# A change to a kernel

A Trainium2 kernel in raw Bass. Each change is traced through the code before it is run; then its result is given, and at the end why.

## The inputs

From the reference program:

~~~python
kernel_name = 'mk_seq_postln_d1_jaxref_r8_7f67aa'
~~~

The reference program's inputs, by name, type and shape:

~~~text
L0_attn_X: float32 [1, 1024, 256]
L0_attn_W_in: float32 [768, 256]
L0_attn_b_in: float32 [768]
L0_attn_W_out: float32 [256, 256]
L0_attn_b_out: float32 [256]
L0_ffn_gate_w: float32 [256, 8]
L0_ffn_fc1_w: float32 [8, 256, 256]
L0_ffn_fc1_b: float32 [8, 256]
L0_ffn_fc2_w: float32 [8, 256, 256]
L0_ffn_fc2_b: float32 [8, 256]
L0_ffn_alpha: float32 [8]
~~~

## The kernel

This version passes the check below. Parts that the changes do not touch are left out, as marked.

~~~python
from contextlib import ExitStack
import numpy as np
import concourse.bass as bass
from concourse import mybir
ALU = mybir.AluOpType
PE, DVE, SP = mybir.EngineType.PE, mybir.EngineType.DVE, mybir.EngineType.SP
BF16 = mybir.dt.bfloat16
I32 = mybir.dt.int32
ACT = mybir.ActivationFunctionType
AX_X = mybir.AxisListType.X
F32 = mybir.dt.float32
F32R = mybir.dt.float32r
P = 128
ROPE_THETA = 10000.0
LN_EPS = 1e-5
NORM_FLOOR = 1e-12
SLOT_TILES = 14
STEPS = 21
W1_SLOTS = 4
ROUTED = 7
DENSE_BEHIND = 2
POOL_DENSE = 3
GATHERED_FIRST = 5
OUT_LOW = 32
HOT_GROUPS = ((0, 8), (8, 14))
MASKED = -3.0e38
WARM_LOADS = 11
def layer_kernel(nc, x_tok, x_t, w_kv_t, w_q_t, w_out_t, b_rows, b_out, rope_tok, rope_t,
                 columns, tables, expert_w, fc2_b, out, x1_rows, pair_rows):
    _, T, D = x_tok.shape
    S = T * P
    KD = D // P
    E = expert_w.shape[0]
    ROT = 2 * rope_tok.shape[-1]
    HALF = rope_tok.shape[-1]
    NH = S // 512
    TPH = T // NH
    TS = SLOT_TILES
    RT = ROUTED
    FIRST_ROUTED = T - RT
    assert (D, KD, NH, E, T) == (256, 2, 2, 8, 8)
    with ExitStack() as ctx:
        def sb(name, shape, dt=F32):
            return ctx.enter_context(nc.sbuf_tensor(name, shape, dt))
        def sem(name):
            return ctx.enter_context(nc.semaphore(name))
        ps = ctx.enter_context(nc.psum_tensor("ps", [P, 8, 512], F32))
        early = sb("early", [P, 4 * S])
        xT = early[:, 0:KD * S].rearrange("p (k s) -> p k s", k=KD)
        wkv = sb("wkv", [P, KD, 2 * D])
# ... lines 51 to 67 left out
        def table(n):
            at[0] += n
            return tab[:, at[0] - n:at[0]]
# ... lines 71 to 91 left out
        qT = sb("qT", [P, S])
# ... lines 93 to 95 left out
        acc = sb("acc", [P, T, D])
# ... lines 97 to 99 left out
        stats = sb("stats", [P, T, 6])
        mv = sb("mv", [P, T, 2])
        sd = sb("sd", [P, T])
        table_unused = sb("table_unused", [P, 2])
        rstd = sb("rstd", [P, T])
        shift = sb("shift", [P, T])
        ident = sb("ident", [P, P])
# ... lines 107 to 111 left out
        which = sb("which", [P, 2, T])
# ... lines 113 to 123 left out
        base = sb("base", [P, E], BF16)
# ... lines 125 to 141 left out
        w_parts = sb("w_parts", [P, 3, 2 * RT], BF16)
        step_w = sb("step_w", [P, 3, STEPS, 2 * RT], BF16)
        scatter_i = sb("scatter_i", [P, TS], I32)
        gather_i = sb("gather_i", [P, TS], I32)
        choice_i = sb("choice_i", [P, TS], I32)
        first = sb("first", [P, TS])
        passed = sb("passed", [P, STEPS, E - 1])
        eps_s = sb("eps_s", [P, STEPS])
        w_off = sb("w_off", [P, STEPS], I32)
        e_no = sb("e_no", [P, STEPS], I32)
        b_off = sb("b_off", [P, STEPS], I32)
        y_off = sb("y_off", [P, STEPS], I32)
        step_at = sb("step_at", [P, STEPS])
# ... lines 155 to 157 left out
        g0 = sb("g0", [P, 2, KD, P])
        y0 = sb("y0", [P, 2, D])
        g = sb("g", [P, 2, KD, P])
        w1_now = rT[:].rearrange("p a (b k d) -> p (a b) k d", b=W1_SLOTS // 2, k=KD)
        x1T = early[:, 0:KD * S].rearrange("p (t k c) -> p t k c", t=T, k=KD)
        xs = early
        y_acc = kv[:].rearrange("p t d -> p (t d)")
        def g_flat(half_no):
            return (gT_hi, gT_lo)[half_no][:].bitcast(F32).rearrange("p k s -> p (k s)")
        def xg(i):
            return g_flat(i // 8)[:, (i % 8) * D:(i % 8 + 1) * D]
        def pair(t, k):
            return g_flat(t // 4)[:, (t % 4) * 2 * D + k * D:(t % 4) * 2 * D + (k + 1) * D]
        l_wq, l_wout, l_brow, l_rtok, l_rT, l_cols, l_b2, l_b2_all, l_x, l_bo = (
# ... lines 172 to 175 left out
        l_pair = [sem(f"l_pair{t}") for t in range(T)]
        stored, x1_stored, scattered = sem("stored"), sem("x1_stored"), sem("scattered")
# ... lines 178 to 182 left out
        q_mm, q_raw_ok, qab_ok, q_other_ok, q_rot_ok, q_sum1_ok, q_hi_ok, q_rot_lo0_ok, q_rot_lo1_ok, q_pass_lo_ok = (
            sem(n) for n in "q_mm q_raw_ok qab_ok q_other_ok q_rot_ok q_sum1_ok q_hi_ok q_rot_lo0_ok q_rot_lo1_ok q_pass_lo_ok".split())
# ... lines 185 to 188 left out
            sem(n) for n in "ident0 ident_ok const_ok all_ones_ok earlier_ok".split())
        lg_mm, route, gap_ok, th_ok, wt_ok, alp_sel_ok, alp_of_ok, chosen_ok, base_ok, pos_mm, keys_ok, tile_id_ok, hot_ok, inv_mm, idx_ok, scatter_ok, w_parts_ok, step_w_ok, w_mm, first_ok, w_off_ok, y_off_ok, w_side, b_off_ok, w_step_ok, e_no_ok = (
            sem(n) for n in "lg_mm route gap_ok th_ok wt_ok alp_sel_ok alp_of_ok chosen_ok base_ok pos_mm keys_ok tile_id_ok hot_ok inv_mm idx_ok scatter_ok w_parts_ok step_w_ok w_mm first_ok w_off_ok y_off_ok w_side b_off_ok w_step_ok e_no_ok".split())
        xs_mm, xs_ok, fc1_mm, g_ok, fc2_mm, acc0_ok, y_read, y_ok = (
            sem(n) for n in "xs_mm xs_ok fc1_mm g_ok fc2_mm acc0_ok y_read y_ok".split())
        w1_in = [sem(f"w1_in{i}") for i in range(W1_SLOTS)]
        x0T_ok, comb0_ok, comb0T_mm, comb0T_ok, d_fc1_mm, d_g_ok, d_fc2_mm, d_y_ok, d_sum_ok, d_add_ok, pool_sum_ok = (
            sem(n) for n in "x0T_ok comb0_ok comb0T_mm comb0T_ok d_fc1_mm d_g_ok d_fc2_mm d_y_ok d_sum_ok d_add_ok pool_sum_ok".split())
        sum2_ok, stats2_ok, mv2_ok, sd2_ok, rstd2_ok, shift2_ok, out_ok, out_dve_ok = (
            sem(n) for n in "sum2_ok stats2_ok mv2_ok sd2_ok rstd2_ok shift2_ok out_ok out_dve_ok".split())
        def raw(part):
            return part.bitcast(F32)
        def half(n):
            return slice(n * 512, (n + 1) * 512)
        def tile(t):
            return slice(t * P, (t + 1) * P)
        POOL_ROTATES = ((0, 2), (2, 4), (4, 6), (6, 8))
        def pairs(ap):
            return ap.rearrange("p t (c i) -> p t c i", c=2)
        def rotary_product(t0, t1, part, c):
            tiles = slice(t0, t1)
            return (pairs((rot_a, rot_b)[part][:, tiles, :])[:, :, c, :],
                    pairs(kv[:, tiles, 0:ROT])[:, :, c if part == 0 else 1 - c, :], rtok[:, part, tiles, :])
        def rotary_sum(t0, t1, c):
            tiles = slice(t0, t1)
            return (pairs(kv[:, tiles, 0:ROT])[:, :, c, :], pairs(rot_a[:, tiles, :])[:, :, c, :],
                    pairs(rot_b[:, tiles, :])[:, :, c, :])
        EVEN, ODD = slice(0, HALF), slice(HALF, ROT)
        Q_BANK = ((4, 5), (0, 1))
        X1T_BANK = (2, 3, 0, 2, 3, 0, 2, 3)
        LG_BANK, POS_BANK, INV_BANK = 1, 4, 1
        COMB_BANK = 2
        INV_AT, W_AT = 128, 256
        W_BANK = INV_BANK
        def x1T_before(t):
            return (t + 1) // 2, t // 2
        def loaded(engine, row, most, reason, s0=0, s1=STEPS):
            _, values = nc.values_load_multi_w_load_instructions(row[0:1, s0:s1], engines=[engine], min_val=0, max_val=most,
                                                                 skip_runtime_bounds_check_because=reason)
            return list(values)
        XS_BANK, H_BANK, Y_BANK = (0, 2), (3, 6), (5, 7)
        POOL_SUMS = (2, 4, 6)
        DENSE_AHEAD = E - DENSE_BEHIND
        def dense_expert(n):
            return n if n < DENSE_AHEAD else E + DENSE_AHEAD - n
        DENSE_LAST = (E - 1, E - 2)
        def two(bank, i):
            return ps[:, bank[i % 2], 0:D]
        block = ctx.enter_context(nc.Block())
        @block.sync
        def _(sp):
            def load_x_t(c):
                part = slice(c * 256, (c + 1) * 256)
                sp.dma_start(xT[:, :, part], x_t[:, :, part]).then_inc(l_xT[c], 16)
            sp.dma_start(wkv[:, 0, :], w_kv_t[:, 0, :]).then_inc(l_wkv[0], 16)
            load_x_t(0)
            sp.dma_start(wkv[:, 1, :], w_kv_t[:, 1, :]).then_inc(l_wkv[1], 16)
            load_x_t(1)
            sp.dma_start(bkv[:], b_rows.partition_broadcast(P)).then_inc(l_brow, 16)
            load_x_t(2)
            load_x_t(3)
            sp.dma_start(bo[:], b_out).then_inc(l_bo, 16)
            sp.dma_start(rtok[:], rope_tok).then_inc(l_rtok, 16)
            sp.dma_start(wq[:], w_q_t).then_inc(l_wq, 16)
            sp.dma_start(acc[:], x_tok).then_inc(l_x, 16)
            sp.dma_start(cols[:], columns).then_inc(l_cols, 16)
            sp.dma_start(rT[:], rope_t).then_inc(l_rT, 16)
            sp.dma_start(wout[:], w_out_t).then_inc(l_wout, 16)
            sp.dma_start(b2[:], fc2_b).then_inc(l_b2, 16)
            sp.dma_start(b2_all[:], fc2_b.rearrange("e d -> (e d)").partition_broadcast(P)).then_inc(l_b2_all, 16)
            sp.dma_start(tab[:], tables).then_inc(l_tab, 16)
            for e in range(E):
                sp.dma_start(wres[:, :, e, :], expert_w[e]).then_inc(l_exp, 16)
            for j in range(T // 2):
                if j < T // 2 - 1:
                    sp.wait_ge(x1_ok, 2 * j + 2)
                else:
                    sp.wait_ge(x1_last_ok, 2)
                sp.dma_start(x1_rows.rearrange("(p t) d -> p t d", t=T)[:, 2 * j:2 * j + 2, :],
                             x1[:, 2 * j:2 * j + 2, :]).then_inc(x1_stored, 16)
            sp.wait_ge(e_no_ok, 1)
            experts = loaded(SP, e_no, E - 1, "counts of E - 1 comparisons", 0, W1_SLOTS)
            for s in range(STEPS):
                if s == W1_SLOTS:
                    experts += loaded(SP, e_no, E - 1, "counts of E - 1 comparisons", W1_SLOTS, STEPS)
                if s >= W1_SLOTS:
                    sp.wait_ge(fc1_mm, s - W1_SLOTS + 1)
                sp.dma_start(w1_now[:, s % W1_SLOTS, :, :],
                             expert_w[bass.ds(experts[s], 1), :, 0:KD, :].rearrange("e p k d -> p (e k) d"))\
                  .then_inc(w1_in[s % W1_SLOTS], 16)
            sp.wait_ge(scattered, 16 * TS)
            for t in range(FIRST_ROUTED, T):
                sp.dma_start(g_flat(t // 4)[:, (t % 4) * 2 * D:(t % 4 + 1) * 2 * D],
                             pair_rows.rearrange("(p t k) d -> p (t k d)", t=T, k=2)
                             [:, t * 2 * D:(t + 1) * 2 * D]).then_inc(l_pair[t], 16)
            for j in range(T // 2):
                if j < T // 2 - 1:
                    sp.wait_ge(out_ok, 2 * j + 2)
                else:
                    sp.wait_ge(out_dve_ok, 2)
                sp.dma_start(out[2 * j * P:(2 * j + 2) * P, :].rearrange("(t p) d -> p t d", p=P),
                             z[:, 2 * j:2 * j + 2, :]).then_inc(stored, 16)
            sp.wait_ge(stored, 16 * (T // 2))
        @block.gpsimd
        def _(pool):
            g_ = nc.gpsimd
            g_.memset(raw(ones[:]), 1.0).then_inc(ones_ok, 1)
            g_.memset(ident[:], 0.0).then_inc(ident0, 1)
            g_.memset(eps[:], LN_EPS).then_inc(const_ok, 1)
            g_.memset(all_ones[:], 1.0).then_inc(all_ones_ok, 1)
            g_.memset(chosen[:, RT, :], 0.0).then_inc(all_ones_ok, 1)
            g_.iota(lane_key[:], pattern=[[1, P], [0, HOT_GROUPS[0][1]]], base=0, channel_multiplier=0,
                    allow_small_or_imprecise_dtypes=True).then_inc(keys_ok, 1)
            g_.iota(tile_key[:], pattern=[[P, TS], [0, 2 * RT]], base=0, channel_multiplier=0,
                    allow_small_or_imprecise_dtypes=True).then_inc(keys_ok, 1)
            g_.iota(step_key[:], pattern=[[1, STEPS], [0, 2 * RT]], base=-E, channel_multiplier=0,
                    allow_small_or_imprecise_dtypes=True).then_inc(keys_ok, 1)
            g_.iota(ids[:, 0, :], pattern=[[0, 2 * RT]], base=0, channel_multiplier=2 * T,
                    allow_small_or_imprecise_dtypes=True).then_inc(keys_ok, 1)
            g_.iota(ids[:, 1, :].rearrange("p (k t) -> p k t", k=2), pattern=[[1, 2], [2, RT]], base=2 * FIRST_ROUTED,
                    channel_multiplier=0, allow_small_or_imprecise_dtypes=True).then_inc(keys_ok, 1)
            g_.iota(step_at[:], pattern=[[D, STEPS]], base=0, channel_multiplier=0,
                    allow_small_or_imprecise_dtypes=True).then_inc(keys_ok, 1)
            pool.wait_ge(all_ones_ok, 1)
            g_.affine_select(out=earlier[:], in_=all_ones[:], compare_op=ALU.is_gt, fill=0.0, base=0,
                            pattern=[[1, P]], channel_multiplier=-1).then_inc(earlier_ok, 1)
            pool.wait_ge(ident0, 1)
            g_.affine_select(out=ident[:], in_=ident[:], compare_op=ALU.not_equal, fill=1.0, base=0,
                            pattern=[[-1, P]], channel_multiplier=1).then_inc(ident_ok, 1)
            pool.wait_ge(l_bo, 16)
            g_.tensor_copy(bo_parts[:], bo[:]).then_inc(bo_hi_ok, 1)
# ... lines 320 to 336 left out
            pool.wait_ge(q_raw_ok, 1)
            g_.tensor_tensor(qb[EVEN, 1, :], qT[ODD, half(1)], rT[ODD, 1, half(1)], ALU.mult).then_inc(q_other_ok, 1)
            pool.wait_ge(q_other_ok, 1)
            pool.wait_ge(qab_ok, 5)
            g_.tensor_tensor(qT[:, half(1)], qa[:, 1, :], qb[:, 1, :], ALU.add).then_inc(q_sum1_ok, 1)
            pool.wait_ge(q_hi_ok, 4)
            g_.tensor_tensor(gT_lo[:, 0, half(1)], qT[:, half(1)], raw(gT_hi[:, 0, half(1)]),
                            ALU.subtract).then_inc(q_rot_lo1_ok, 1)
            def gather(i):
                g_.indirect_dma_start(out=xg(i), out_offset=None, in_=x1_rows[:, :],
                                      in_offset=bass.IndirectOffsetOnAxis(ap=gather_i[:, i:i + 1], axis=0))\
                  .then_inc(x_in[i], 16)
            def scatter(i):
                pool.wait_ge(y_ok, i + E)
                g_.indirect_dma_start(out=pair_rows[:, :],
                                      out_offset=bass.IndirectOffsetOnAxis(ap=scatter_i[:, i:i + 1], axis=0),
                                      in_=y_acc[:, i * D:(i + 1) * D], in_offset=None)\
                  .then_inc(scattered, 16)
            def dense_add(n):
                pool.wait_ge(d_y_ok, n + 1)
                if n >= 1:
                    pool.wait_ge(d_sum_ok, n)
                g_.tensor_tensor(acc[:, 0, :], x1[:, 0, :] if n == 0 else acc[:, 0, :], y0[:, n % 2, :],
                                 ALU.add).then_inc(d_sum_ok, 1)
            sides = [0]
            def w_side_of(ins):
                sides[0] += 1
                ins.then_inc(w_side, 1)
                pool.wait_ge(w_side, sides[0])
            routed = slice(FIRST_ROUTED, T)
            pool.wait_ge(l_cols, 16)
            pool.wait_ge(chosen_ok, 1)
            g_.tensor_tensor(alp_sel[:].rearrange("p (k t) e -> p k t e", k=2), sel[:, :, routed, :],
                             alp.unsqueeze(1).unsqueeze(1).to_broadcast([P, 2, RT, E]), ALU.mult).then_inc(alp_sel_ok, 1)
            pool.wait_ge(wt_ok, 1)
            pool.wait_ge(alp_of_ok, 1)
            w_side_of(g_.tensor_tensor(w_of[:].rearrange("p (k t) -> p k t", k=2), wt[:, :, routed],
# ... lines 374 to 382 left out
            pool.wait_ge(x1_stored, 16 * (T // 2))
            pool.wait_ge(idx_ok, 1)
            for i in range(TS):
                if i >= GATHERED_FIRST:
                    pool.wait_ge(xs_ok, i - GATHERED_FIRST + 1)
                gather(i)
                if i == 1:
                    dense_add(2)
            pool.wait_ge(scatter_ok, 1)
            for i in range(TS):
                scatter(i)
            for t in POOL_SUMS:
                pool.wait_ge(l_pair[t], 16)
                g_.tensor_tensor(acc[:, t, :], pair(t, 0), pair(t, 1), ALU.add).then_inc(pool_sum_ok, 1)
        @block.scalar
        def _(act):
            a = nc.scalar
            def x_high(c):
                part = slice(c * 256, (c + 1) * 256)
                act.wait_ge(l_xT[c], 16)
                a.copy(fT_hi[:, :, part], xT[:, :, part]).then_inc(xT_hi_ok, 1)
            for k in range(KD):
                act.wait_ge(l_wkv[k], 16)
                a.copy(wkv_hi[:, k, :], wkv[:, k, :]).then_inc(wkv_hi_ok, 1)
                x_high(k)
            x_high(2)
# ... lines 409 to 411 left out
            def k_square(t):
                act.wait_ge(kv_ok, t + 1)
                a.activation(gT_lo[:, t // TPH, (t % TPH) * D:(t % TPH + 1) * D], kv[:, t, 0:D], ACT.Square,
                             accum_out=ksq[:, t:t + 1]).then_inc(ksq_ok, 1)
            def k_norm(n):
                act.wait_ge(ksq_ok, (n + 1) * TPH)
                q4 = slice(n * TPH, (n + 1) * TPH)
                a.activation(knorm[:, q4], ksq[:, q4], ACT.Sqrt).then_inc(knorm_ok, 1)
            def v_scaled(t):
                act.wait_ge(krec_ok, t // TPH + 1)
                a.activation(z[:, t, :], kv[:, t, D:2 * D], ACT.Copy, scale=krec[:, t:t + 1]).then_inc(vs_ok, 1)
            for t in range(TPH):
                k_square(t)
# ... lines 425 to 435 left out
            def q_raw():
                act.wait_ge(q_mm, 3)
                a.activation(qT[:, half(1)], ps[:, Q_BANK[1][0], :], ACT.Identity,
                             bias=bq[:, 0:1]).then_inc(q_raw_ok, 1)
            def q_pass(n):
                act.wait_ge(q_mm, 2 * n + 2)
                a.activation(gT_hi[:, 1, half(n)], ps[:, Q_BANK[n][1], :], ACT.Identity,
                             bias=bq[:, 1:2]).then_inc(q_hi_ok, 1)
            def q_rot_high(n):
                act.wait_ge((q_rot_ok, q_sum1_ok)[n], 1)
                a.copy(gT_hi[:, 0, half(n)], qT[:, half(n)]).then_inc(q_hi_ok, 1)
# ... lines 447 to 457 left out
            def root(j):
                act.wait_ge(mv_ok, 2 * j + 2)
                a.activation(sd[:, 2 * j:2 * j + 2], mv[:, 2 * j:2 * j + 2, 1], ACT.Sqrt,
                             bias=eps[:]).then_inc(sd_ok, 1)
            def x1_across(t):
                act.wait_ge(x1T_mm, t + 1)
                a.copy(x1T[:, t, :, :], ps[:, X1T_BANK[t], 0:D].rearrange("p (k c) -> p k c", k=KD))\
                 .then_inc(x1T_ok, 1)
            act.wait_ge(const_ok, 1)
            def normalise(j, src, dst, shifts, done):
                act.wait_ge(shifts, j + 1)
                for t in (2 * j, 2 * j + 1):
                    a.activation(dst[:, t, :], src[:, t, :], ACT.Identity, scale=rstd[:, t:t + 1],
                                 bias=shift[:, t:t + 1]).then_inc(done, 1)
# ... lines 472 to 484 left out
            def dense_gelu(e):
                act.wait_ge(d_fc1_mm, e + 1 if e < DENSE_AHEAD else DENSE_AHEAD + 1 + DENSE_LAST.index(e))
                if e >= 2:
                    act.wait_ge(d_fc2_mm, e - 1 if e < DENSE_AHEAD else DENSE_AHEAD + 1)
                for m in range(KD):
                    a.activation(g0[:, e % 2, m, :], two(H_BANK, e)[:, tile(m)], ACT.Gelu,
                                 bias=b1[:, e, m:m + 1]).then_inc(d_g_ok, 1)
            def dense_out(n):
                act.wait_ge(d_fc2_mm, n + 1)
                if n >= 2:
                    act.wait_ge(d_sum_ok, n - 1)
                e = dense_expert(n)
                a.activation(y0[:, n % 2, :], two(Y_BANK, n), ACT.Copy, scale=comb0[:, e:e + 1]).then_inc(d_y_ok, 1)
            def gelu(s):
                act.wait_ge(fc1_mm, s + 1)
                if s >= 2:
                    act.wait_ge(fc2_mm, s - 1)
                for m in range(KD):
                    a.activation(g[:, s % 2, m, :], two(H_BANK, s)[:, tile(m)], ACT.Gelu,
                                 bias=b1_flat[:, m:m + KD * (E - 1) + 1][:, bass.ds(b1_at[s], 1)]).then_inc(g_ok, 1)
            def residual(i):
                act.wait_ge(x_in[i], 16)
                a.activation(y_acc[:, i * D:(i + 1) * D], xg(i), ACT.Copy, scale=first[:, i:i + 1]).then_inc(acc0_ok, 1)
            dense_gelu(0)
            dense_gelu(1)
            act.wait_ge(gap_ok, 1)
            a.activation(th[:], gap[:], ACT.Tanh, scale=0.5).then_inc(th_ok, 1)
            act.wait_ge(comb0_ok, 1)
            dense_out(0)
            act.wait_ge(comb0T_mm, 1)
            a.copy(comb0T[:], ps[0:E, COMB_BANK, 0:P]).then_inc(comb0T_ok, 1)
            for e in range(2, DENSE_AHEAD):
                dense_gelu(e)
# ... lines 518 to 524 left out
                gelu(s)
                if s + 1 < TS:
                    residual(s + 1)
            for e in DENSE_LAST:
                dense_gelu(e)
            a.activation(table_unused[:, 1:2], eps[:], ACT.Sqrt)
            def root2(j):
                act.wait_ge(mv2_ok, 2 * j + 2)
                a.activation(sd[:, 2 * j:2 * j + 2], mv[:, 2 * j:2 * j + 2, 1], ACT.Sqrt,
                             bias=eps[:]).then_inc(sd2_ok, 1)
            def normalise2(j):
                act.wait_ge(shift2_ok, j + 1)
                for t in (2 * j, 2 * j + 1):
                    a.activation(z[:, t, :], acc[:, t, :], ACT.Identity, scale=rstd[:, t:t + 1],
                                 bias=shift[:, t:t + 1]).then_inc(out_ok, 1)
            root2(0)
            root2(1)
            normalise2(0)
            root2(2)
            normalise2(1)
# ... lines 545 to 547 left out
        def _(dve):
            v = nc.vector
            def kv_low(k):
                dve.wait_ge(wkv_hi_ok, k + 1)
                v.tensor_tensor(wkv_lo[:, k, :], wkv[:, k, :], raw(wkv_hi[:, k, :]),
                                ALU.subtract).then_inc(wkv_lo_ok, 1)
            def x_low(c):
                part = slice(c * 256, (c + 1) * 256)
                dve.wait_ge(xT_hi_ok, c + 1)
                v.tensor_tensor(fT_lo[:, :, part], xT[:, :, part], raw(fT_hi[:, :, part]),
                                ALU.subtract).then_inc(xT_lo_ok, 1)
            def kv_out(t):
                dve.wait_ge(kv_mm, t + 1)
                v.tensor_tensor(kv[:, t, :], ps[:, t % 4, :], bkv[:], ALU.add).then_inc(kv_ok, 1)
            def k_reciprocal(n):
                q4 = slice(n * TPH, (n + 1) * TPH)
                dve.wait_ge(knorm_ok, n + 1)
                v.tensor_scalar(kfloor[:, q4], knorm[:, q4], NORM_FLOOR, None, ALU.max).then_inc(kfloor_ok, 1)
                dve.wait_ge(kfloor_ok, n + 1)
                v.reciprocal(krec[:, q4], kfloor[:, q4]).then_inc(krec_ok, 1)
# ... lines 568 to 585 left out
            def q_turn(n, to, fr):
                v.scalar_tensor_tensor(out=qb[to, n, :], in0=ps[fr, Q_BANK[n][0], :], scalar=bq[fr, 0:1],
                                       in1=rT[fr, 1, half(n)], op0=ALU.add, op1=ALU.mult).then_inc(qab_ok, 1)
            def q_straight(n):
                v.scalar_tensor_tensor(out=qa[:, n, :], in0=ps[:, Q_BANK[n][0], :], scalar=bq[:, 0:1],
                                       in1=rT[:, 0, half(n)], op0=ALU.add, op1=ALU.mult).then_inc(qab_ok, 1)
            def q_pass_low(n):
                dve.wait_ge(q_hi_ok, (1, 3)[n])
                v.scalar_tensor_tensor(out=gT_lo[:, 1, half(n)], in0=ps[:, Q_BANK[n][1], :], scalar=bq[:, 1:2],
                                       in1=raw(gT_hi[:, 1, half(n)]), op0=ALU.add,
                                       op1=ALU.subtract).then_inc(q_pass_lo_ok, 1)
            def q_rotate():
                dve.wait_ge(qab_ok, 3)
                v.tensor_tensor(qT[:, half(0)], qa[:, 0, :], qb[:, 0, :], ALU.add).then_inc(q_rot_ok, 1)
# ... lines 600 to 625 left out
            def first_sum(j):
                for t in (2 * j, 2 * j + 1):
                    dve.wait_ge(o_mm, t + 1)
                    v.scalar_tensor_tensor(out=z[:, t, :], in0=acc[:, t, :], scalar=2.0, in1=ps[:, 4 + t % 4, 0:D],
                                           op0=ALU.mult, op1=ALU.add).then_inc(z_ok, 1)
            def first_stats(j):
                for t in (2 * j, 2 * j + 1):
                    dve.wait_ge(z_ok, t + 1)
                    v.bn_stats(stats[:, t, :], z[:, t, :]).then_inc(stats_ok, 1)
                for t in (2 * j, 2 * j + 1):
                    dve.wait_ge(stats_ok, t + 1)
                    v.bn_aggr(mv[:, t, :], stats[:, t, :]).then_inc(mv_ok, 1)
            def norm_scales(j, roots, recs, done):
                two = slice(2 * j, 2 * j + 2)
                dve.wait_ge(roots, j + 1)
                v.reciprocal(rstd[:, two], sd[:, two]).then_inc(recs, 1)
                dve.wait_ge(recs, j + 1)
                v.scalar_tensor_tensor(out=shift[:, two], in0=mv[:, two, 0], scalar=-1.0, in1=rstd[:, two],
                                       op0=ALU.mult, op1=ALU.mult).then_inc(done, 1)
            def x1_across(t):
                dve.wait_ge(x1T_mm, t + 1)
                v.tensor_copy(x1T[:, t, :, :], ps[:, X1T_BANK[t], 0:D].rearrange("p (k c) -> p k c", k=KD))\
                 .then_inc(x1T_odd_ok, 1)
# ... lines 649 to 662 left out
            def normalise_last(src, dst, roots, recs, done):
                dve.wait_ge(roots, T // 2)
                v.reciprocal(rstd[:, T - 2:T], sd[:, T - 2:T]).then_inc(recs, 1)
                dve.wait_ge(recs, T // 2)
                for t in (T - 2, T - 1):
                    v.tensor_scalar(dst[:, t, :], src[:, t, :], mv[:, t, 0:1], rstd[:, t:t + 1],
                                    ALU.subtract, ALU.mult).then_inc(done, 1)
# ... lines 670 to 673 left out
            def step(ins):
                steps[0] += 1
                ins.then_inc(route, 1)
                dve.wait_ge(route, steps[0])
            def per_tile(ap):
                return ap.unsqueeze(2).to_broadcast([P, T, E])
# ... lines 680 to 685 left out
            def largest(k, src):
                step(v.reduce_max(top[:, k, :], src, axis=AX_X))
                if k == 1:
                    v.tensor_tensor(gap[:], top[:, 0, :], top[:, 1, :], ALU.subtract).then_inc(gap_ok, 1)
                step(v.tensor_tensor(hit[:], src, per_tile(top[:, k, :]), ALU.is_equal))
                step(v.tensor_tensor(hit[:], hit[:], order_b, ALU.mult))
                step(v.reduce_max(which[:, k, :], hit[:], axis=AX_X))
                step(v.tensor_tensor(sel[:, k, :, :], order_b, per_tile(which[:, k, :]), ALU.is_equal))
# ... lines 694 to 729 left out
            v.tensor_tensor(tile_id[:], tile_hot[:].unsqueeze(1).to_broadcast([P, 2, TS, 2 * RT]),
                            ids[:].unsqueeze(2).to_broadcast([P, 2, TS, 2 * RT]), ALU.mult).then_inc(tile_id_ok, 1)
            for hot, (i0, i1) in zip(lane_hot, HOT_GROUPS):
                n = i1 - i0
                v.tensor_tensor(hot[:], lane_key[:, :, 0:n], lane_of[:, i0:i1].unsqueeze(1).to_broadcast([P, P, n]),
                                ALU.is_equal).then_inc(hot_ok, 1)
            step(v.scalar_tensor_tensor(out=step_of[:].rearrange("p (k t) -> p k t", k=2),
                                        in0=tile_of[:].rearrange("p (k t) -> p k t", k=2), scalar=1.0 / P,
# ... lines 738 to 743 left out
            dve.wait_ge(scatter_ok, 1)
            v.tensor_scalar(gather_i[:], scatter_i[:], 1, None, ALU.logical_shift_right).then_inc(idx_ok, 1)
            dve.wait_ge(w_parts_ok, 1)
            v.tensor_tensor(step_w[:], step_hot[:].unsqueeze(1).to_broadcast([P, 3, STEPS, 2 * RT]),
                            w_parts[:].unsqueeze(2).to_broadcast([P, 3, STEPS, 2 * RT]), ALU.mult).then_inc(step_w_ok, 1)
            v.tensor_scalar(w_off[:], eps_s[:], float(D), None, ALU.mult).then_inc(w_off_ok, 1)
            v.tensor_scalar(b_off[:], eps_s[:], float(KD), None, ALU.mult).then_inc(b_off_ok, 1)
            v.scalar_tensor_tensor(out=y_off[:], in0=eps_s[:], scalar=float(-D), in1=step_at[:],
                                   op0=ALU.mult, op1=ALU.add).then_inc(y_off_ok, 1)
            step(v.tensor_scalar(choice_i[:], scatter_i[:], 1, None, ALU.bitwise_and))
            v.tensor_scalar(first[:], choice_i[:], -1.0, 1.0, ALU.mult, ALU.add).then_inc(first_ok, 1)
            def x_evict(i):
                dve.wait_ge(xs_mm, i + 1)
                v.tensor_copy(xs[:, i * D:(i + 1) * D], two(XS_BANK, i)).then_inc(xs_ok, 1)
            def dense_add(n):
                dve.wait_ge(d_fc2_mm, n + 1)
                if n == POOL_DENSE:
                    dve.wait_ge(d_sum_ok, POOL_DENSE)
                else:
                    dve.wait_ge(d_add_ok, n - POOL_DENSE)
                e = dense_expert(n)
                if n == DENSE_AHEAD:
                    add = v.tensor_tensor(acc[:, 0, :], acc[:, 0, :], two(Y_BANK, n), ALU.add)
                else:
                    add = v.scalar_tensor_tensor(out=acc[:, 0, :], in0=two(Y_BANK, n), scalar=comb0[:, e:e + 1],
                                                 in1=acc[:, 0, :], op0=ALU.mult, op1=ALU.add)
                add.then_inc(d_add_ok, 1)
            dense_add(POOL_DENSE)
            dve.wait_ge(y_off_ok, 1)
# ... lines 773 to 784 left out
            def y_add(s):
                dve.wait_ge(fc2_mm, s + 1)
                at_expert = nc.s_assert_within(s * D - offs[s], 0, (E - 1) * D,
                                               skip_runtime_bounds_check_because="a step's expert is the step less its tile")
                v.tensor_tensor(y_plus[:, s % 2, :], two(Y_BANK, s), b2_all[:, bass.ds(at_expert, D)],
                                ALU.add).then_inc(y_read, 1)
                dve.wait_ge(y_read, s + 1)
                dve.wait_ge(acc0_ok, min(s + 1, TS))
                if s >= 1:
                    dve.wait_ge(y_ok, s)
                part = y_acc[:, bass.ds(offs[s], D)]
                v.scalar_tensor_tensor(out=part, in0=y_plus[:, s % 2, :], scalar=w_step[:, s:s + 1], in1=part,
                                       op0=ALU.mult, op1=ALU.add).then_inc(y_ok, 1)
            for s in range(STEPS + 1):
                if 3 <= s + 2 < TS:
                    x_evict(s + 2)
                if s >= 1:
                    y_add(s - 1)
            def last_sum(t):
                dve.wait_ge(l_pair[t], 16)
                v.tensor_tensor(acc[:, t, :], pair(t, 0), pair(t, 1), ALU.add).then_inc(sum2_ok, 1)
            def last_stats(j):
                for t in (2 * j, 2 * j + 1):
                    if t == 0:
                        dve.wait_ge(d_add_ok, E + 1 - POOL_DENSE)
                    elif t in POOL_SUMS:
                        dve.wait_ge(pool_sum_ok, POOL_SUMS.index(t) + 1)
                    else:
                        dve.wait_ge(sum2_ok, j + 1)
                    v.bn_stats(stats[:, t, :], acc[:, t, :]).then_inc(stats2_ok, 1)
                for t in (2 * j, 2 * j + 1):
                    dve.wait_ge(stats2_ok, t + 1)
                    v.bn_aggr(mv[:, t, :], stats[:, t, :]).then_inc(mv2_ok, 1)
            dense_add(DENSE_AHEAD + 1)
            dense_add(DENSE_AHEAD + 2)
            last_sum(1)
            last_stats(0)
            last_sum(3)
            norm_scales(0, sd2_ok, rstd2_ok, shift2_ok)
            last_stats(1)
            last_sum(5)
            norm_scales(1, sd2_ok, rstd2_ok, shift2_ok)
            last_stats(2)
            last_sum(7)
            norm_scales(2, sd2_ok, rstd2_ok, shift2_ok)
            last_stats(3)
            dve.wait_ge(sd2_ok, T // 2)
            v.reciprocal(rstd[:, T - 2:T], sd[:, T - 2:T]).then_inc(rstd2_ok, 1)
            dve.wait_ge(rstd2_ok, T // 2)
            for t in (T - 2, T - 1):
                v.tensor_scalar(z[:, t, :], acc[:, t, :], mv[:, t, 0:1], rstd[:, t:t + 1],
                                ALU.subtract, ALU.mult).then_inc(out_dve_ok, 1)
        @block.tensor
        def _(pe):
            def product(dst, terms, opened=False):
                for k, (lh, ll, rh, rl) in enumerate(terms):
                    nc.tensor.matmul(dst, lh, rh, start=k == 0 and not opened, stop=False)
                    nc.tensor.matmul(dst, lh, rl, start=False, stop=False)
                    last = nc.tensor.matmul(dst, ll, rh, start=False, stop=k == len(terms) - 1)
                return last
            def stay_warm(n, bank=1, at=0):
                for _ in range(n):
                    nc.tensor.matmul(ps[:, bank, at:at + P], raw(ones[:]), raw(ones[:]), start=True, stop=True)
# ... lines 848 to 861 left out
            def q_block(n, m):
                bank = Q_BANK[n][m]
                if bank < 4:
                    pe.wait_ge(kv_ok, 4 + bank + 1)
                product(ps[:, bank, :], [(wq_hi[:, k, tile(m)], wq_lo[:, k, tile(m)],
                                          fT_hi[:, k, half(n)], fT_lo[:, k, half(n)]) for k in range(KD)])\
                    .then_inc(q_mm, 1)
            def feature_sum(t):
                pe.wait_ge(vs_ok, t + 1)
                pe.wait_ge(rot_ok, t // 2 + 1)
                for k in range(KD):
                    last = nc.tensor.matmul(ps[:, 2 + k, 0:P], kv[:, t, tile(k)], z[:, t, tile(k)],
                                            start=t == 0, stop=t == T - 1)
                return last
# ... lines 876 to 897 left out
            def gate(t):
                even, odd = x1T_before(t + 1)
                if t % 2:
                    pe.wait_ge(x1T_odd_ok, odd)
                else:
                    pe.wait_ge(x1T_ok, even)
                for k in range(KD):
                    last = nc.tensor.matmul(ps[:, LG_BANK, t * E:(t + 1) * E], x1T[:, t, k, :], gw[:, k, :],
                                            start=k == 0, stop=k == KD - 1)
                last.then_inc(lg_mm, 1)
            def out_bias(t):
                nc.tensor.matmul(ps[:, 4 + t % 4, 0:D], ones[0:OUT_LOW + 1, :], bo_parts[:], start=True, stop=False)
# ... lines 910 to 945 left out
            def dense_fc1(e):
                if 2 <= e < DENSE_AHEAD:
                    pe.wait_ge(d_g_ok, 2 * e - 2)
                for m in range(KD):
                    for k in range(KD):
                        last = nc.tensor.matmul(two(H_BANK, e)[:, tile(m)], wres[:, k, e, tile(m)], x0T[:, k, :],
                                                start=k == 0, stop=k == KD - 1)
                last.then_inc(d_fc1_mm, 1)
            def dense_fc2(n):
                if 2 <= n < POOL_DENSE + 2:
                    pe.wait_ge(d_y_ok, n - 1)
                elif POOL_DENSE + 2 <= n <= DENSE_AHEAD:
                    pe.wait_ge(d_add_ok, n - POOL_DENSE - 1)
                if n == DENSE_AHEAD:
                    pe.wait_ge(comb0T_ok, 1)
                    nc.tensor.matmul(two(Y_BANK, n), comb0T[:], b2[:], start=True, stop=True).then_inc(d_fc2_mm, 1)
                    return
                e = dense_expert(n)
                pe.wait_ge(d_g_ok, 2 * e + 2 if e < DENSE_AHEAD else 2 * (DENSE_AHEAD + 1 + DENSE_LAST.index(e)))
                for k in range(KD):
                    last = nc.tensor.matmul(two(Y_BANK, n), g0[:, e % 2, k, :], wres[:, KD + k, e, :],
                                            start=k == 0, stop=k == KD - 1)
                last.then_inc(d_fc2_mm, 1)
            flat = chosen[:].rearrange("p t e -> p (t e)")
            def places():
                pe.wait_ge(earlier_ok, 1)
                pe.wait_ge(all_ones_ok, 2)
                pe.wait_ge(z_ok, T)
                pe.wait_ge(chosen_ok, 1)
                nc.tensor.matmul(ps[:, POS_BANK, 0:(RT + 1) * E], earlier[:], flat, start=True, stop=False)
                for back in range(1, RT):
                    nc.tensor.matmul(ps[:, POS_BANK, back * E:RT * E], all_ones[:], flat[:, 0:(RT - back) * E],
                                     start=False, stop=False)
                pe.wait_ge(base_ok, 1)
                nc.tensor.matmul(ps[:, POS_BANK, 0:(RT + 1) * E].rearrange("p (t e) -> p t e", e=E), all_ones[:],
                                 base[:].unsqueeze(1).to_broadcast([P, RT + 1, E]), start=False, stop=True).then_inc(pos_mm, 1)
            def pair_lane(i):
                group = 0 if i < HOT_GROUPS[0][1] else 1
                return lane_hot[group][:, :, i - HOT_GROUPS[group][0]]
            def inverted(group):
                pe.wait_ge(tile_id_ok, 1)
                pe.wait_ge(hot_ok, group + 1)
                for i in range(*HOT_GROUPS[group]):
                    last = nc.tensor.matmul(ps[:, INV_BANK, INV_AT:INV_AT + 2 * TS], pair_lane(i),
                                            tile_id[:, :, :, i].rearrange("p c j -> p (c j)"),
                                            start=i == 0, stop=i == 2 * RT - 1)
                return last
            def step_weights():
                pe.wait_ge(step_w_ok, 1)
                for i in range(2 * RT):
                    last = nc.tensor.matmul(ps[:, W_BANK, W_AT:W_AT + 3 * STEPS], pair_lane(i),
                                            step_w[:, :, :, i].rearrange("p c s -> p (c s)"),
                                            start=i == 0, stop=i == 2 * RT - 1)
                last.then_inc(w_mm, 1)
# ... lines 1000 to 1022 left out
            def x_across(i):
                pe.wait_ge(x_in[i], 16)
                if i >= 2:
                    pe.wait_ge(xs_ok, i - 1)
                for k in range(KD):
                    last = nc.tensor.transpose(two(XS_BANK, i)[:, tile(k)], xg(i)[:, tile(k)], ident[:])
                last.then_inc(xs_mm, 1)
            def weights(blk, s):
                return wres[:, blk, :, :].rearrange("p e d -> p (e d)")[:, bass.ds(e_off[s], D)]
# ... lines 1032 to 1046 left out
            def fc2(s):
                pe.wait_ge(g_ok, 2 * s + 2)
                if s >= 2:
                    pe.wait_ge(y_read, s - 1)
                else:
                    pe.wait_ge(d_add_ok, DENSE_AHEAD + 1 - POOL_DENSE)
                for k in range(KD):
                    last = nc.tensor.matmul(two(Y_BANK, s), g[:, s % 2, k, :], weights(KD + k, s),
                                            start=k == 0, stop=k == KD - 1)
                last.then_inc(fc2_mm, 1)
            pe.wait_ge(comb0T_ok, 1)
            x_across(0)
            x_across(1)
# ... lines 1060 to 1065 left out
                    pe.wait_ge(g_ok, 2 * STEPS - 2)
                    dense_fc1(DENSE_LAST[0])
                if s + 2 < TS:
                    x_across(s + 2)
                if s >= 1:
                    fc2(s - 1)
            dense_fc1(DENSE_LAST[1])
            pe.wait_ge(y_read, STEPS - 1)
            dense_fc2(DENSE_AHEAD + 1)
            pe.wait_ge(y_read, STEPS)
            dense_fc2(DENSE_AHEAD + 2)
def kernel(**inputs):
    import concourse.bacc as bacc
    from concourse.bass_utils import run_bass_kernel_spmd
    a = {k.replace("L0_", ""): np.asarray(v) for k, v in inputs.items()}
    x = a["attn_X"][0]
    S, D = x.shape
    T, KD, ROT = S // P, D // P, D // 2
    def blocks(m):
        return m.reshape(-1, P, m.shape[-1]).transpose(1, 0, 2)
# ... lines 1086 to 1097 left out
    E = a["ffn_gate_w"].shape[1]
# ... lines 1099 to 1109 left out
    def everywhere(row):
        return np.broadcast_to(np.asarray(row, dtype=np.float32).reshape(-1), (P, np.size(row)))
# ... lines 1112 to 1132 left out
    for name, value in arrays.items():
        value = np.ascontiguousarray(value)
        send[f"in_{name}"] = value
        args.append(nc.dram_tensor(f"in_{name}", value.shape, F32, kind="ExternalInput").ap())
    out = nc.dram_tensor("out", (S, D), F32, kind="ExternalOutput")
    scratch = [nc.dram_tensor(name, shape, F32, kind="Internal").ap()
# ... lines 1139 to 1143 left out
~~~

## The check

Each version is built for the chip and then run in the instruction-level simulator with its race detector on. The run must end, and the outputs must be finite and agree with the reference within bounds. A version can fail by a data race, a semaphore race, a deadlock, NaN or inf, wrong values, a read of memory that it has not written, or a refusal by the build. The simulator fills memory that was never written with NaN and refuses most reads of bytes that still belong to an earlier tile.

## Change 1, to the kernel above

~~~diff
--- before.py
+++ after.py
@@ -20,6 +20,7 @@
 ROUTED = 7
 DENSE_BEHIND = 2
 POOL_DENSE = 3
+HELD = SLOT_TILES - 1
 GATHERED_FIRST = 5
 OUT_LOW = 32
 HOT_GROUPS = ((0, 8), (8, 14))
@@ -145,6 +146,8 @@
         gather_i = sb("gather_i", [P, TS], I32)
         choice_i = sb("choice_i", [P, TS], I32)
         first = sb("first", [P, TS])
+        held_row = sb("held_row", [P, 1])
+        zeros = sb("zeros", [P, 2 * D])
         passed = sb("passed", [P, STEPS, E - 1])
         eps_s = sb("eps_s", [P, STEPS])
         w_off = sb("w_off", [P, STEPS], I32)
@@ -161,6 +164,8 @@
         w1_now = rT[:].rearrange("p a (b k d) -> p (a b) k d", b=W1_SLOTS // 2, k=KD)
         x1T = early[:, 0:KD * S].rearrange("p (t k c) -> p t k c", t=T, k=KD)
         xs = early
+        token_row = qT[:, 0:RT * P]
+        held_hot = wkv[:].rearrange("p k d -> p (k d)")[:, 0:RT * P]
         y_acc = kv[:].rearrange("p t d -> p (t d)")
         def g_flat(half_no):
             return (gT_hi, gT_lo)[half_no][:].bitcast(F32).rearrange("p k s -> p (k s)")
@@ -192,10 +197,10 @@
         xs_mm, xs_ok, fc1_mm, g_ok, fc2_mm, acc0_ok, y_read, y_ok = (
             sem(n) for n in "xs_mm xs_ok fc1_mm g_ok fc2_mm acc0_ok y_read y_ok".split())
         w1_in = [sem(f"w1_in{i}") for i in range(W1_SLOTS)]
-        x0T_ok, comb0_ok, comb0T_mm, comb0T_ok, d_fc1_mm, d_g_ok, d_fc2_mm, d_y_ok, d_sum_ok, d_add_ok, pool_sum_ok = (
-            sem(n) for n in "x0T_ok comb0_ok comb0T_mm comb0T_ok d_fc1_mm d_g_ok d_fc2_mm d_y_ok d_sum_ok d_add_ok pool_sum_ok".split())
-        sum2_ok, stats2_ok, mv2_ok, sd2_ok, rstd2_ok, shift2_ok, out_ok, out_dve_ok = (
-            sem(n) for n in "sum2_ok stats2_ok mv2_ok sd2_ok rstd2_ok shift2_ok out_ok out_dve_ok".split())
+        x0T_ok, comb0_ok, comb0T_mm, comb0T_ok, d_fc1_mm, d_g_ok, d_fc2_mm, d_y_ok, d_sum_ok, d_add_ok, token_row_ok, held_row_ok, held_hot_ok, zeros_ok, l_zero, sum2_ok = (
+            sem(n) for n in "x0T_ok comb0_ok comb0T_mm comb0T_ok d_fc1_mm d_g_ok d_fc2_mm d_y_ok d_sum_ok d_add_ok token_row_ok held_row_ok held_hot_ok zeros_ok l_zero sum2_ok".split())
+        stats2_ok, mv2_ok, sd2_ok, rstd2_ok, shift2_ok, out_ok, out_dve_ok = (
+            sem(n) for n in "stats2_ok mv2_ok sd2_ok rstd2_ok shift2_ok out_ok out_dve_ok".split())
         def raw(part):
             return part.bitcast(F32)
         def half(n):
@@ -227,11 +232,18 @@
                                                                  skip_runtime_bounds_check_because=reason)
             return list(values)
         XS_BANK, H_BANK, Y_BANK = (0, 2), (3, 6), (5, 7)
-        POOL_SUMS = (2, 4, 6)
+        LOADS_ACT = (2, 4, 6)
+        HELD_BANK = (0, 1, 2, 4, 6, 3, 7)
+        def summed(t):
+            return acc[:, 0, :] if t == 0 else ps[:, HELD_BANK[t - FIRST_ROUTED], 0:D]
         DENSE_AHEAD = E - DENSE_BEHIND
         def dense_expert(n):
             return n if n < DENSE_AHEAD else E + DENSE_AHEAD - n
         DENSE_LAST = (E - 1, E - 2)
+        def load_pairs(queue, t):
+            queue.dma_start(g_flat(t // 4)[:, (t % 4) * 2 * D:(t % 4 + 1) * 2 * D],
+                            pair_rows.rearrange("(p t k) d -> p (t k d)", t=T, k=2)
+                            [:, t * 2 * D:(t + 1) * 2 * D]).then_inc(l_pair[t], 16)
         def two(bank, i):
             return ps[:, bank[i % 2], 0:D]
         block = ctx.enter_context(nc.Block())
@@ -259,6 +271,10 @@
             sp.dma_start(tab[:], tables).then_inc(l_tab, 16)
             for e in range(E):
                 sp.dma_start(wres[:, :, e, :], expert_w[e]).then_inc(l_exp, 16)
+            sp.wait_ge(zeros_ok, 1)
+            for t in range(FIRST_ROUTED, T):
+                sp.dma_start(pair_rows.rearrange("(p t k) d -> p (t k d)", t=T, k=2)[:, t * 2 * D:(t + 1) * 2 * D],
+                             zeros[:]).then_inc(l_zero, 16)
             for j in range(T // 2):
                 if j < T // 2 - 1:
                     sp.wait_ge(x1_ok, 2 * j + 2)
@@ -276,11 +292,10 @@
                 sp.dma_start(w1_now[:, s % W1_SLOTS, :, :],
                              expert_w[bass.ds(experts[s], 1), :, 0:KD, :].rearrange("e p k d -> p (e k) d"))\
                   .then_inc(w1_in[s % W1_SLOTS], 16)
-            sp.wait_ge(scattered, 16 * TS)
+            sp.wait_ge(scattered, 16 * HELD)
             for t in range(FIRST_ROUTED, T):
-                sp.dma_start(g_flat(t // 4)[:, (t % 4) * 2 * D:(t % 4 + 1) * 2 * D],
-                             pair_rows.rearrange("(p t k) d -> p (t k d)", t=T, k=2)
-                             [:, t * 2 * D:(t + 1) * 2 * D]).then_inc(l_pair[t], 16)
+                if t not in LOADS_ACT:
+                    load_pairs(sp, t)
             for j in range(T // 2):
                 if j < T // 2 - 1:
                     sp.wait_ge(out_ok, 2 * j + 2)
@@ -295,6 +310,7 @@
             g_.memset(raw(ones[:]), 1.0).then_inc(ones_ok, 1)
             g_.memset(ident[:], 0.0).then_inc(ident0, 1)
             g_.memset(eps[:], LN_EPS).then_inc(const_ok, 1)
+            g_.memset(zeros[:], 0.0).then_inc(zeros_ok, 1)
             g_.memset(all_ones[:], 1.0).then_inc(all_ones_ok, 1)
             g_.memset(chosen[:, RT, :], 0.0).then_inc(all_ones_ok, 1)
             g_.iota(lane_key[:], pattern=[[1, P], [0, HOT_GROUPS[0][1]]], base=0, channel_multiplier=0,
@@ -364,6 +380,9 @@
                 ins.then_inc(w_side, 1)
                 pool.wait_ge(w_side, sides[0])
             routed = slice(FIRST_ROUTED, T)
+            pool.wait_ge(q_rot_lo0_ok, 1)
+            g_.iota(token_row.rearrange("p (t c) -> p t c", t=RT), pattern=[[1, RT], [T, P]], base=FIRST_ROUTED,
+                    channel_multiplier=0, allow_small_or_imprecise_dtypes=True).then_inc(token_row_ok, 1)
             pool.wait_ge(l_cols, 16)
             pool.wait_ge(chosen_ok, 1)
             g_.tensor_tensor(alp_sel[:].rearrange("p (k t) e -> p k t e", k=2), sel[:, :, routed, :],
@@ -389,11 +408,14 @@
                 if i == 1:
                     dense_add(2)
             pool.wait_ge(scatter_ok, 1)
-            for i in range(TS):
+            pool.wait_ge(token_row_ok, 1)
+            pool.wait_ge(held_row_ok, 1)
+            pool.wait_ge(l_zero, 16 * RT)
+            for i in range(HELD):
                 scatter(i)
-            for t in POOL_SUMS:
-                pool.wait_ge(l_pair[t], 16)
-                g_.tensor_tensor(acc[:, t, :], pair(t, 0), pair(t, 1), ALU.add).then_inc(pool_sum_ok, 1)
+                if i < RT:
+                    g_.tensor_scalar(held_hot[:, tile(i)], token_row[:, tile(i)], held_row[:, 0:1], None,
+                                     ALU.is_equal).then_inc(held_hot_ok, 1)
         @block.scalar
         def _(act):
             a = nc.scalar
@@ -528,6 +550,9 @@
             for e in DENSE_LAST:
                 dense_gelu(e)
             a.activation(table_unused[:, 1:2], eps[:], ACT.Sqrt)
+            act.wait_ge(scattered, 16 * HELD)
+            for t in LOADS_ACT:
+                load_pairs(act, t)
             def root2(j):
                 act.wait_ge(mv2_ok, 2 * j + 2)
                 a.activation(sd[:, 2 * j:2 * j + 2], mv[:, 2 * j:2 * j + 2, 1], ACT.Sqrt,
@@ -535,7 +560,7 @@
             def normalise2(j):
                 act.wait_ge(shift2_ok, j + 1)
                 for t in (2 * j, 2 * j + 1):
-                    a.activation(z[:, t, :], acc[:, t, :], ACT.Identity, scale=rstd[:, t:t + 1],
+                    a.activation(z[:, t, :], summed(t), ACT.Identity, scale=rstd[:, t:t + 1],
                                  bias=shift[:, t:t + 1]).then_inc(out_ok, 1)
             root2(0)
             root2(1)
@@ -752,6 +777,8 @@
                                    op0=ALU.mult, op1=ALU.add).then_inc(y_off_ok, 1)
             step(v.tensor_scalar(choice_i[:], scatter_i[:], 1, None, ALU.bitwise_and))
             v.tensor_scalar(first[:], choice_i[:], -1.0, 1.0, ALU.mult, ALU.add).then_inc(first_ok, 1)
+            dve.wait_ge(idx_ok, 1)
+            v.tensor_copy(held_row[:], gather_i[:, HELD:HELD + 1]).then_inc(held_row_ok, 1)
             def x_evict(i):
                 dve.wait_ge(xs_mm, i + 1)
                 v.tensor_copy(xs[:, i * D:(i + 1) * D], two(XS_BANK, i)).then_inc(xs_ok, 1)
@@ -800,39 +827,30 @@
                     x_evict(s + 2)
                 if s >= 1:
                     y_add(s - 1)
-            def last_sum(t):
-                dve.wait_ge(l_pair[t], 16)
-                v.tensor_tensor(acc[:, t, :], pair(t, 0), pair(t, 1), ALU.add).then_inc(sum2_ok, 1)
             def last_stats(j):
                 for t in (2 * j, 2 * j + 1):
                     if t == 0:
                         dve.wait_ge(d_add_ok, E + 1 - POOL_DENSE)
-                    elif t in POOL_SUMS:
-                        dve.wait_ge(pool_sum_ok, POOL_SUMS.index(t) + 1)
                     else:
-                        dve.wait_ge(sum2_ok, j + 1)
-                    v.bn_stats(stats[:, t, :], acc[:, t, :]).then_inc(stats2_ok, 1)
+                        dve.wait_ge(sum2_ok, t)
+                    v.bn_stats(stats[:, t, :], summed(t)).then_inc(stats2_ok, 1)
                 for t in (2 * j, 2 * j + 1):
                     dve.wait_ge(stats2_ok, t + 1)
                     v.bn_aggr(mv[:, t, :], stats[:, t, :]).then_inc(mv2_ok, 1)
             dense_add(DENSE_AHEAD + 1)
             dense_add(DENSE_AHEAD + 2)
-            last_sum(1)
             last_stats(0)
-            last_sum(3)
+            last_stats(1)
             norm_scales(0, sd2_ok, rstd2_ok, shift2_ok)
-            last_stats(1)
-            last_sum(5)
+            last_stats(2)
             norm_scales(1, sd2_ok, rstd2_ok, shift2_ok)
-            last_stats(2)
-            last_sum(7)
+            last_stats(3)
             norm_scales(2, sd2_ok, rstd2_ok, shift2_ok)
-            last_stats(3)
             dve.wait_ge(sd2_ok, T // 2)
             v.reciprocal(rstd[:, T - 2:T], sd[:, T - 2:T]).then_inc(rstd2_ok, 1)
             dve.wait_ge(rstd2_ok, T // 2)
             for t in (T - 2, T - 1):
-                v.tensor_scalar(z[:, t, :], acc[:, t, :], mv[:, t, 0:1], rstd[:, t:t + 1],
+                v.tensor_scalar(z[:, t, :], summed(t), mv[:, t, 0:1], rstd[:, t:t + 1],
                                 ALU.subtract, ALU.mult).then_inc(out_dve_ok, 1)
         @block.tensor
         def _(pe):
@@ -1069,11 +1087,25 @@
                     x_across(s + 2)
                 if s >= 1:
                     fc2(s - 1)
+            def from_held(t):
+                nc.tensor.matmul(summed(t), held_hot[:, tile(t - FIRST_ROUTED)], y_acc[:, HELD * D:(HELD + 1) * D],
+                                 start=True, stop=False)
             dense_fc1(DENSE_LAST[1])
             pe.wait_ge(y_read, STEPS - 1)
             dense_fc2(DENSE_AHEAD + 1)
+            pe.wait_ge(held_hot_ok, RT)
+            pe.wait_ge(y_ok, STEPS)
+            for t in (1, 2, 3, 4):
+                from_held(t)
             pe.wait_ge(y_read, STEPS)
             dense_fc2(DENSE_AHEAD + 2)
+            pe.wait_ge(d_add_ok, DENSE_AHEAD + 2 - POOL_DENSE)
+            for t in (5, 6, 7):
+                from_held(t)
+            for t in range(FIRST_ROUTED, T):
+                pe.wait_ge(l_pair[t], 16)
+                nc.tensor.matmul(summed(t), ident[:], pair(t, 0), start=False, stop=False)
+                nc.tensor.matmul(summed(t), ident[:], pair(t, 1), start=False, stop=True).then_inc(sum2_ok, 1)
 def kernel(**inputs):
     import concourse.bacc as bacc
     from concourse.bass_utils import run_bass_kernel_spmd
~~~

### Trace

1. The hunks, in order.
- `HELD = SLOT_TILES - 1`, so 13.
- New SBUF: `held_row` [P,1] and `zeros` [P,512], about 2 KiB a partition.
- New views: `token_row` over `qT` columns 0..895, and `held_hot` over `wkv`, 896 of 1024 columns.
- Semaphores: `pool_sum_ok` goes; `token_row_ok`, `held_row_ok`, `held_hot_ok`, `zeros_ok`, `l_zero` come.
- `LOADS_ACT`, `HELD_BANK = (0, 1, 2, 4, 6, 3, 7)`, `summed(t)`, `load_pairs`.
- SP: seven zero stores into `pair_rows`; final loads wait for `16 * HELD`, for t = 1, 3, 5, 7 only.
- Pool: memset of `zeros`, iota of `token_row`, 13 scatters instead of 14, seven `held_hot` compares, sums removed.
- ACT: loads t = 2, 4, 6; `normalise2` reads `summed(t)`.
- DVE: `held_row` copy; sums removed; statistics and last normalise read `summed(t)`; `last_stats` moves earlier.
- PE: `from_held(t)` and two identity matmuls per t.

2. Does the held tile reach the right tokens? The `ids` iotas give pair row 16p + 2t + k, and `gather_i` is `scatter_i` shifted right by one, so 8p + t. The new iota has pattern `[[1, RT], [T, P]]` and base 1: column (t', c) holds 1 + t' + 8c. At t'=0, c=0 that is 1; at t'=3, c=64 it is 516; at t'=6, c=127 it is 1023. Thus `held_hot[lane, t'*128+c]` is 1 exactly where token c of tile t'+1 owns that lane. As `lhsT` it contracts over lanes and puts `y_acc` of tile 13 on partition c. All values are below 1024 and exact in fp32, and `tensor_copy` converts I32 to F32. Two pairs of one token in tile 13 would simply add.

3. What is in the pair rows that are no longer scattered? There are 7·128·2 = 1792 pairs and 14·128 = 1792 lanes, so no lane is padding. The 128 rows of tile 13 hold zeros from SP. Pool waits `l_zero` for 112 = 7·16 before the first scatter, the whole total, so partial DMA increments cannot satisfy it. SP waits `zeros_ok` before reading `zeros`. Sum: held + pair 0 + pair 1, each pair counted once. The residual is inside `y_acc` for a first choice, so it comes along.

4. Can writing `token_row` overtake a reader of `qT`? Half 0 is last used on the way to `q_rot_lo0_ok`, which Pool awaits; its producer is partly left out. For half 1, `pool.wait_ge(q_hi_ok, 4)` covers the ACT copies, and the remaining reader is Pool's own subtract, on the same partitions as the iota. The Trainium skill, GPSIMD Engine Reference, warns that different Q7 cores do not wait for each other between instructions, but one core takes its own share in turn. Here each core reads and overwrites its own partitions. The earlier cross-partition product is waited for through `q_other_ok`. That closes it on the printed lines.

5. Is `wkv` free for `held_hot`? Its printed readers are ACT's `wkv_hi` copy and DVE's `kv_low`, which waits for that copy. Pool writes only after `held_row_ok`, which comes far later on DVE. An alias of `wkv` in omitted lines cannot be seen. `held_row` is read by Pool after that same wait, and DVE waits `idx_ok` before reading `gather_i`. Own waits for `token_row_ok` precede the compares.

6. Are the first four PSUM banks free? For t = 1..4 they are 0, 1, 2, 4. PE waits `y_ok` for 21. DVE runs `x_evict(13)` at s=11, before `y_add(20)`, so banks 0 and 2 have been read; bank 2's `comb0T` copy is covered by `comb0T_ok`. Bank 1's routing and step-weight results feed `scatter_i` and `w_step`, consumed before the y work ends. Bank 4's positions feed the same chain. All closed through `y_ok`.

7. Are banks 6, 3 and 7 free for t = 5, 6, 7? The dense experts 7 and 6 use `H_BANK` 6 and 3. `dense_fc2(7)` waits `d_g_ok` 14, `dense_fc2(8)` waits 16, so both GELUs have read their banks. Bank 7 holds `dense_fc2(7)`. `dense_add(3)` makes `d_add_ok` 1, so `dense_add(7)` makes it 5; PE waits 6+2-3 = 5. Bank 5 keeps `dense_fc2(8)` and is not in `HELD_BANK`.

8. Do the accumulation groups disturb each other? The Trainium skill, PSUM page, says a starting matmul clears the bits of its whole bank in the written quadrants, and that when two groups open at once in the same bank and quadrant both start, the first loses its partial sum. Seven groups lie in seven distinct banks. `dense_fc2(8)` opens in bank 5 meanwhile. Each group runs start, middle, stop. No loss.

9. Could readers collide with PE in one bank? `sum2_ok` rises to t when tile t closes, in order, and `last_stats` waits `sum2_ok` at t. For t=1 bank 0 is read while PE may write bank 1. ACT reads t up to 5 after `shift2_ok`, which follows the `bn_aggr` of that pair. Tiles 6 and 7 are read only by DVE. No bank is shared in time.

10. Do the loads overwrite live `xg`? Tile t=6 lands on `xg(12)` and `xg(13)`. Scatter 12 waits `y_ok` 20, so `y_add(19)` has waited `acc0_ok` 14, which ends `residual(13)`; `x_across(13)` ended before `x_evict(13)`. Both SP and ACT wait 16·13 = 208, the full total of the thirteen scatters. PE waits `l_pair[t]` separately. The held tile is not needed for this.

11. Deadlock? `held_hot_ok` reaches 7 after scatter 6, which needs `y_ok` 14; compare i needs only scatter i issued. PE's `y_ok` 21 needs `fc2(20)`, earlier in PE's queue, its loop head being left out. DVE then needs `d_fc2_mm` for `dense_add(7)`, already issued, and PE's wait for 5 follows. `dense_add(8)` needs `dense_fc2(8)`, which precedes that wait. In the tail, `norm_scales(0)` waits `root2(0)`, needing `mv2_ok` 2. `root2(1)` needs 4, given by `last_stats(1)`, now before `norm_scales(0)`. `root2(2)` needs 6, from `last_stats(2)`. `norm_scales(1)` needs `root2(1)` only. `norm_scales(2)` needs `root2(2)`, which ACT issues after `normalise2(0)` and its `shift2_ok` 1. No cycle.

12. Operands: all Pool operands are in SBUF. DVE and ACT take one PSUM tensor input each, with `mv`, `rstd`, `shift` in SBUF. Matmul operands are fp32 SBUF, 256 output columns within a bank. ACT issues plain DMAs, which its queue allows. The SBUF total cannot be formed and growth is about 2 KiB.

13. Weighing: no printed line leaves a fault. The riskiest new access is `from_held(7)` into bank 7, closed by `pe.wait_ge(d_add_ok, DENSE_AHEAD + 2 - POOL_DENSE)`. Residual doubt lies in omitted aliases of `qT` or `wkv`. The forecast is a pass.

Verdict before the run: it passes the check (chance of passing: 84 in 100).

### Result

The version failed with a data race.

~~~text
RaceCondition: Single-core race (core 0)
WRITE(qT) without proper synchronization with prior op READ(qT) which is Pool instruction #48, but this WRITE is only synchronized with Pool instructions through #47.
Prior Instruction I-345 :  PL TensorTensor wait:S[q_hi_ok]>=4 out=[dt.float32r@gT_lo_set+512:[[2048, 128], [1, 512]]] in=[dt.float32@qT_set+512:[[1024, 128], [1, 512]], dt.float32@gT_hi_set+512:[[2048, 128], [1, 512]]] op=AluOpType.subtract  update:S[q_rot_lo1_ok]++1
Current Instruction I-347 :  PL Iota wait:S[q_rot_lo0_ok]>=1 out=[dt.float32@qT_set:[[1024, 128], [1, 896]]] pattern=[[1, 7], [8, 128]] base=1 channel_multiplier=0  update:S[token_row_ok]++1
~~~

## Trying a fix

The message names a write-after-read race on `qT`. I-345, Pool #48, is the subtract that reads `qT[:, half(1)]`, columns 512 to 1023, and raises `q_rot_lo1_ok`. I-347 is the `token_row` iota added by the change; it writes columns 0 to 895, so 512 to 895 overlap. Pool has waited only through #47: `q_hi_ok` at 4 precedes the subtract and `q_rot_lo0_ok` speaks of half 0. Step 4 took queue order and equal partitions for completion, which the check does not accept. The repair must supply the subtract's completion before the iota. Its own `q_rot_lo1_ok`, raised by 1, gives that directly; moving `token_row` would need another free 896-column place. The other new Pool reuse, `held_hot` over `wkv`, follows `token_row_ok` and `held_row_ok` and shows no same-engine reader.

~~~diff
--- before.py
+++ after.py
@@ -382,4 +382,5 @@
             routed = slice(FIRST_ROUTED, T)
             pool.wait_ge(q_rot_lo0_ok, 1)
+            pool.wait_ge(q_rot_lo1_ok, 1)
             g_.iota(token_row.rearrange("p (t c) -> p t c", t=RT), pattern=[[1, RT], [T, P]], base=FIRST_ROUTED,
                     channel_multiplier=0, allow_small_or_imprecise_dtypes=True).then_inc(token_row_ok, 1)
~~~

The iota now follows completion of the last printed reader of `qT` half 1, while `q_rot_lo0_ok` and `q_hi_ok` cover half 0 and the ACT copies. The subtract stands earlier in Pool's queue and raises the awaited semaphore itself, so no cycle arises, and no space is added. What remains is a second fault hidden behind the first, in the reused PSUM banks, in `wkv` or in left-out readers; the printed waits close those, so a pass is likely. Chance of passing: 84 in 100.

The patched version passed the check.

The run confirms that the one wait ends the reported race and that the check finds no second fault behind it; the patched version was not run on a chip. It cures what the check reports, keeps the whole change, and gives up only the iota's overlap with the end of the subtract. The forecast says of its listed risks, "left-out readers" among them, "the printed waits close those". For lines that are not shown, that was a guess. That `q_rot_lo0_ok` covers half 0 also rests on left-out lines, since its producer is not printed.

## Why change 1 failed

The rule is the detector's: on Pool, a write after an earlier Pool read of the same bytes needs a semaphore wait that covers that read, or an explicit drain between; queue order does not count. Before the change no printed line wrote `qT` after the subtract, so nothing had to wait for its read to end.

By the Trainium skill's GPSIMD page a chip should not be harmed (not run): both instructions start at partition 0, so each core overwrites only partitions whose share of the subtract it has already finished. There the page and the check differ.

The trace in hindsight. Step 4 went wrong. It found the exact pair, "the remaining reader is Pool's own subtract, on the same partitions as the iota", and closed it with "one core takes its own share in turn". That argument fits the skill's account of the cores, but it assumed that the race detector grants the same order; no step tested that.

The printed code warned otherwise. Pool waits on its own increments in `pool.wait_ge(q_other_ok, 1)`, in `dense_add` through `d_sum_ok`, and in `w_side_of`. The subtract carries an increment that no line added by the change waits for.

Step 13 then wrote "no printed line leaves a fault", which is false, ranked `from_held(7)` as the riskiest access and put the doubt in omitted aliases, although the decisive overlap was printed. The patched version passed with that access untouched, and the recounted arithmetic in steps 2, 3, 7 and 10 holds.

To carry over. When a change reuses a buffer for a new Pool write, list every earlier Pool access to the overlapping columns and require a wait that covers that access, or an explicit drain between: this detector does not accept Pool queue order, even where each core touches only its own partitions.
